# A change to a kernel

A Trainium2 kernel in raw Bass. Each change is traced through the code before it is run; then its result is given, and at the end why.

## The inputs

From the reference program:

~~~python
kernel_name = 'mk_decoder_preln_d1_seqx_r4_07fc2c'
~~~

The reference program's inputs, by name, type and shape:

~~~text
x: float32 [4, 512, 256]
ctx_768: float32 [4, 1024, 192]
mask_BxS2_bf1: bool [4, 1024]
L0_attn_Wq: float32 [256, 1024]
L0_attn_Wk: float32 [256, 1024]
L0_attn_Wv: float32 [256, 1024]
L0_attn_Wo: float32 [1024, 256]
L0_attn_Kq: float32 [16, 64, 64]
L0_attn_Kk: float32 [16, 64, 64]
L0_xattn_Wq: float32 [256, 256]
L0_xattn_Wk: float32 [192, 256]
L0_xattn_Wv: float32 [192, 256]
L0_xattn_Wo: float32 [256, 256]
L0_ffn_gate_w: float32 [256, 8]
L0_ffn_w1: float32 [8, 256, 512]
L0_ffn_b1: float32 [8, 512]
L0_ffn_ln1_g: float32 [8, 512]
L0_ffn_ln1_b: float32 [8, 512]
L0_ffn_w2: float32 [8, 512, 256]
L0_ffn_b2: float32 [8, 256]
L0_ffn_ln_g: float32 [256]
L0_ffn_ln_b: float32 [256]
~~~

## The kernel

This version passes the check below. Parts that the changes do not touch are left out, as marked.

~~~python
from contextlib import ExitStack
import concourse.bass as bass
from concourse import mybir
P = 128
F32 = mybir.dt.float32
BF16 = mybir.dt.bfloat16
I32 = mybir.dt.int32
U32 = mybir.dt.uint32
U8 = mybir.dt.uint8
ALU = mybir.AluOpType
ACT = mybir.ActivationFunctionType
AX_X = mybir.AxisListType.X
B, L, D = 4, 512, 256
T = B * L // P
TB = L // P
KD = D // P
# ... lines 17 to 19 left out
G = 4
# ... lines 21 to 26 left out
    def __init__(self, eng, sem, base=0):
        self.eng, self.sem, self.base, self.n = eng, sem, base, 0
# ... lines 29 to 38 left out
def linear_attention(nc, x, Wq, Wk, Wv, Wo, Kq, Kk, xr):
    with ExitStack() as ctx:
        def sb(name, shape, dt=F32):
            return ctx.enter_context(nc.sbuf_tensor(name, shape, dt))
        def ps(name, shape, dt=F32):
            return ctx.enter_context(nc.psum_tensor(name, shape, dt))
        def sem(name):
            return ctx.enter_context(nc.semaphore("a_" + name))
        ident = sb("a_ident", [P, P])
        causal = sb("a_causal", [P, P])
        w_raw = sb("w_raw", [P, 2, KD, H * HD])
        k_diag = sb("k_diag", [P, 2, H // 2, P])
        w_t = sb("w_t", [P, 2, 4, P])
        w_feat = sb("w_feat", [P, 2, KD, H * HD])
        wv = sb("wv", [P, KD, H * HD])
        wo = sb("wo", [P, H // 2, D])
        stats = sb("a_stats", [P, T, 6])
        mv = sb("a_mv", [P, T, 2])
        rstd = sb("a_rstd", [P, T])
        xn = sb("a_xn", [P, D])
        xT = sb("a_xT", [P, 2, KD, P])
# ... lines 60 to 64 left out
        fT = [sb("kfT", [P, 2, G, P]), sb("qfT", [P, 2, G, P])]
# ... lines 66 to 79 left out
        y_ps = pW[:, 0:D]
        x_ps = pW[:, D:2 * D]
# ... lines 82 to 103 left out
        with nc.Block() as block:
            @block.sync
            def _(sp):
                sp.dma_start(xr[:, :, :], x.rearrange("b (c p) d -> p (b c) d", p=P)).then_inc(s_x, 16)
                for m, w in enumerate((Wk, Wq)):
# ... lines 109 to 115 left out
                sp.dma_start(wv[:, :, :], Wv.rearrange("(k p) n -> p k n", p=P)).then_inc(s_wv, 16)
                sp.dma_start(wo[:, :, :], Wo.rearrange("(k p) n -> p k n", p=P)).then_inc(s_wo, 16)
            @block.gpsimd
            def _(pool):
# ... lines 120 to 128 left out
                def scale(m, t, par):
                    wait(pool, summed[m], t + 1)
                    e = feat[m][:, par].rearrange("p h (s f) -> p (h s) f", s=2)
                    nc.gpsimd.tensor_tensor(e, e, fsum[:, m].unsqueeze(2).broadcast_to([P, 2 * H, HD]),
# ... lines 133 to 147 left out
            def _(pe):
# ... lines 149 to 176 left out
                def x_transposes(t):
                    wait(pe, xn_ready, t + 1)
                    wait(pe, x1_done, t - 2)
                    for k in range(KD):
                        ins = pe.transpose(x_ps[:, P * k:P * k + P], xn[:, P * k:P * k + P], ident[:, :])
                    ins.then_inc(x_tr, 1)
                def project(w, half, par, done):
                    for k in range(KD):
                        ins = pe.matmul(pP[:, 512 * half:512 * half + 512], xT[:, par, k, :],
                                        w[:, k, 512 * half:512 * half + 512],
                                        start=(k == 0), stop=(k == KD - 1))
# ... lines 188 to 208 left out
                def chunk_scores(t, g):
# ... lines 210 to 212 left out
                    for h in range(G):
                        ins = pe.matmul(pA[:, h, :], fT[0][:, g % 2, h, :], fT[1][:, g % 2, h, :],
# ... lines 215 to 223 left out
                def outputs(b, c, g, par):
# ... lines 225 to 230 left out
                    for h in range(G):
                        if c:
                            pe.matmul(o_ps[:, h, :], fT[1][:, g % 2, h, :], state[:, G * g + h, :],
# ... lines 234 to 301 left out
            def _(act):
# ... lines 303 to 310 left out
                def x_copy(t, par):
                    wait(act, x_tr, t + 1)
                    wait(act, v_proj, 2 * (t - 1))
                    nc.scalar.copy(xT[:, par], x_ps.rearrange("p (k n) -> p k n", k=KD)).then_inc(xT_ready, 1)
# ... lines 315 to 325 left out
                def f_copies(t, g):
                    for m in (1, 0):
                        wait(act, f_tr[m], 4 * t + g + 1)
                        wait(act, o_done, 4 * t + g - 1)
                        nc.scalar.copy(fT[m][:, g % 2], pT[m][:, :].rearrange("p (h n) -> p h n", h=G)
# ... lines 331 to 374 left out
            def _(dve):
                own = Chain(dve, s_dve)
                dve.wait_ge(s_x, 16)
                for t in range(T):
                    own.did(nc.vector.bn_stats(stats[:, t, :], xr[:, t, :]))
                own.wait()
                for t in range(T):
                    own.did(nc.vector.bn_aggr(mv[:, t, :], stats[:, t, :]))
# ... lines 383 to 387 left out
                def normalise(t):
                    wait(dve, x_tr, t)
                    nc.vector.tensor_scalar(xn[:, :], xr[:, bass.ds(t, 1), :].rearrange("p a d -> p (a d)"),
# ... lines 391 to 393 left out
                for r in range(ROUNDS):
                    wait(dve, w_mm, r + 1)
                    m, col = r // 4, 2 * P * (r % 4)
                    nc.vector.tensor_copy(
                        w_feat[:, m, :, col:col + 2 * P].rearrange("p k (j n) -> p j k n", j=2),
                        pP[:, 512 * (r % 2):512 * (r % 2) + 512].rearrange("p (j k n) -> p j k n", j=2, k=KD)
                    ).then_inc(w_cp, 1)
                def shift(m, t, half, par, own):
# ... lines 402 to 408 left out
                    nc.vector.tensor_tensor(feat[m][:, par, hs, 0:HD], f,
                                            hi[:, m, hs].unsqueeze(2).broadcast_to([P, H // 2, HD]), ALU.subtract)
                    nc.vector.tensor_tensor(feat[m][:, par, hs, HD:F2],
                                            lo[:, m, hs].unsqueeze(2).broadcast_to([P, H // 2, HD]), f,
# ... lines 413 to 424 left out
                def mask(t, g):
                    wait(dve, a_done, 4 * t + g + 1)
                    wait(dve, o_done, 4 * t + g - 1)
                    nc.vector.tensor_tensor(am[:, g % 2], pA[:, :, :],
                                            causal[:, :].unsqueeze(1).broadcast_to([P, G, P]),
# ... lines 430 to 438 left out
                def normalise_o(t, g, own):
# ... lines 440 to 446 left out
                    nc.vector.tensor_tensor(
                        o_sb[:, 256 * g:256 * g + 256].rearrange("p (h d) -> p h d", h=G),
                        o_ps[:, :, 0:HD], rz[:, :].unsqueeze(2).broadcast_to([P, G, HD]),
                        ALU.mult).then_inc(o_norm, 1)
                def residual(t):
                    wait(dve, y_done, t + 1)
                    xt = xr[:, bass.ds(t, 1), :].rearrange("p a d -> p (a d)")
# ... lines 454 to 467 left out
                mask(0, 0)
                before = own.n
                def batch(b, last):
                    own = Chain(dve, s_dve, DVE_BATCH * b + before)
                    for c in range(TB):
                        t, par = TB * b + c, c % 2
                        has1, has2 = not (last and c == TB - 1), not (last and c >= TB - 2)
                        for g in range(G):
# ... lines 476 to 479 left out
                            if g < G - 1:
                                mask(t, g + 1)
# ... lines 482 to 497 left out
                        if has1:
                            mask(t + 1, 0)
                    assert last or own.n == DVE_BATCH, own.n
                batch(0, False)
                with dve.Fori(1, B - 1) as b:
                    batch(b, False)
                batch(B - 1, True)
CD = 192
CS = CD // 2
M = 1024
JT = M // P
XH, XD = 16, 16
XV = 32
PAIRS = ((0, 0), (0, 1), (1, 0), (1, 1), (0, 2), (2, 0))
AUG = XD * len(PAIRS)
# ... lines 513 to 519 stand in the diff
        def ps(name, shape, dt=F32):
            return ctx.enter_context(nc.psum_tensor(name, shape, dt))
        def sem(name):
            return ctx.enter_context(nc.semaphore("b_" + name))
        ident = sb("b_ident", [P, P])
        ident_h = sb("b_ident_h", [P, P], BF16)
        wq = sb("b_wq", [P, KD, D])
        wo = sb("b_wo", [P, KD, D])
        wk = sb("b_wk", [CS, 2, D])
        wv = sb("b_wv", [CS, 2, D])
        m_col = sb("m_col", [P, B, JT], U8)
        any_on = sb("any_on", [P, B])
        big = sb("big", [P, B])
        q_scale = sb("q_scale", [P, B])
        bias = sb("bias", [P, G, JT])
        last_row = sb("last_row", [P, 1])
        other_rows = sb("other_rows", [P, 1])
        row_gain = sb("row_gain", [P, B])
        row_base = sb("row_base", [P, B])
        q_aug = sb("q_aug", [P, L], BF16)
        mv = sb("b_mv", [P, T, 2])
        rstd = sb("b_rstd", [P, T])
        xn = sb("b_xn", [P, TB, D])
        xT = sb("b_xT", [P, KD, L])
        cx = sb("cx", [P, JT, CD])
        cT = sb("cT", [CS, 2, M])
# ... lines 546 to 553 stand in the diff
        max_rest = sb("max_rest", [P, TB, G])
        max_parts = sb("max_parts", [P, TB, G, XV], BF16)
        pt = sb("pt", [P, 2, G, L])
        ot = sb("ot", [P, L])
        rz = sb("b_rz", [P, TB, G])
        o = sb("b_o", [P, TB, D])
        oT = xT
        m_row = qs[:, 1, 0:4, :].rearrange("p h n -> p (h n)").bitcast(U8).rearrange("p (b m) -> p b m", b=B)
        k_aug = ks[:, 1, 0:B, :]
        pS1 = ps("pS1", [P, 2, M])
        pS2 = ps("pS2", [P, 2, L])
        pO = ps("b_pO", [P, L])
        pM = ps("pM", [P, 512])
        s_wk, s_scale, s_w, s_mask, s_cx, s_id = sem("wk"), sem("scale"), sem("w"), sem("mask"), sem("cx"), sem("ident")
        s_dve, s_act = sem("dve"), sem("act")
        s_z, s_row, s_var, s_std, s_aug = sem("zero"), sem("row"), sem("var"), sem("std"), sem("aug")
        xn_ready = sem("xn")
        filled, emptied = sem("filled"), sem("emptied")
# ... lines 572 to 578 stand in the diff
        s2_done, exp_done, av_done, ot_ready = sem("s2"), sem("exp"), sem("av"), sem("ot")
        N_LOAD = 16 * (len(PAIRS) + 1)
        def small_steps(hg, j, first, last):
            plan = {(0, 2): [("o_turn", 3)] * (not first)}
            for g in range(1, G):
                plan[g, 2] = [("o_turn", g - 1)]
            if not first:
                plan[0, 3], plan[0, 4] = [("oT", 0)], [("oT", 1)]
                plan[0, 5], plan[0, 6] = [("y", 0)], [("y", 1)]
            for g in range(G):
                plan[g, 6] = plan.get((g, 6), []) + [("m_turn", g + 1)] * (g < G - 1 or not last)
            if not last:
                plan[0, 0], plan[0, 1], plan[0, 7], plan[1, 0] = [[("cT", i)] for i in range(4)]
# ... lines 592 to 612 left out
        def steps_of(first, last):
            return sum(len(small_steps(g, j, first, last)) for g in range(G) for j in range(JT))
# ... lines 615 to 623 left out
        with nc.Block() as block:
            @block.sync
            def _(sp):
                def load_cx(b):
                    sp.dma_start(cx[:, :, :], ctx_in[b].rearrange("(j p) c -> p j c", p=P)).then_inc(s_cx, 16)
                def load_k(b, heads, done):
                    for s, pair in enumerate(PAIRS):
                        sp.dma_start(ks[XD * s:XD * s + XD, b % 2, heads],
                                     k_scr[b, pair[1]].rearrange("(h d) n -> d h n", d=XD)[:, heads]).then_inc(done, 16)
                def load_k_aug(b, heads, done):
                    sp.dma_start(ks[AUG:KR, b % 2, heads],
                                 aug_scr[b].unsqueeze(1).broadcast_to([4, heads.stop - heads.start, M])
                                 ).then_inc(done, 16)
                def load_q(b, heads, done):
                    for s, pair in enumerate(PAIRS):
                        sp.dma_start(qs[XD * s:XD * s + XD, b % 2, heads],
                                     q_scr[b, pair[0]].rearrange("(h d) n -> d h n", d=XD)[:, heads]).then_inc(done, 16)
                    sp.dma_start(qs[AUG:KR, b % 2, heads],
                                 q_aug[AUG:KR, :].unsqueeze(1).broadcast_to([4, heads.stop - heads.start, L])
                                 ).then_inc(done, 16)
                def store_k(b):
                    for half in range(2):
                        n = 3 * b + half
                        wait(sp, split_done, 2 * (n + 1))
                        for c in range(3):
                            sp.dma_start(k_scr[b, c].rearrange("(m p) n -> p m n", p=P)[:, :, 512 * half:512 * half + 512],
# ... lines 650 to 652 left out
                def store_q(b):
                    n = 3 * b + 2
                    wait(sp, split_done, 2 * (n + 1))
                    for c in range(3):
                        sp.dma_start(q_scr[b, c].rearrange("(m p) n -> p m n", p=P),
# ... lines 658 to 660 left out
                for w, src in ((wk, Wk), (wv, Wv)):
                    sp.dma_start(w[:, :, :], src.rearrange("(s p) n -> p s n", p=CS)).then_inc(s_wk, 16)
                flat = mask.rearrange("b m -> (b m)").unsqueeze(0)
                sp.dma_start(m_row.rearrange("p b m -> p (b m)"),
                             flat.broadcast_to([P, B * M])).then_inc(s_mask, 16)
                with nc.allow_non_contiguous_dma(reason="4096 bytes of the mask"):
                    sp.dma_start(m_col[:, :, :], mask.rearrange("b (j p) -> p b j", p=P)).then_inc(s_mask, 16)
                for w, src in ((wq, Wq), (wo, Wo)):
# ... lines 669 to 671 left out
                now, later, every = slice(0, G), slice(G, XH), slice(0, XH)
                store_k(0)
                load_k(0, now, first_loaded)
                sp.wait_ge(s_aug, B + 1)
                for b in range(B):
                    sp.dma_start(aug_scr[b], k_aug[AUG:KR, b]).then_inc(aug_stored, 16)
                sp.wait_ge(aug_stored, 16 * B)
                load_k_aug(0, now, first_loaded)
                store_q(0)
                load_q(0, now, first_loaded)
                load_k(0, later, k_loaded)
                load_k_aug(0, later, k_loaded)
                load_q(0, later, q_loaded)
                for b in range(1, B):
                    n = sum(len(small_steps(0, j, b == 1, False)) for j in range(JT)) + 1
                    if b + 1 < B:
                        wait(sp, filled, n + (START if b == 1 else steps_before(b - 1)))
                        load_cx(b + 1)
                    store_k(b)
                    wait(sp, s2_done, G * JT * G * (b - 1))
                    load_k(b, every, k_loaded)
# ... lines 693 to 698 stand in the diff
                pool.memset(last_row[:, :], 0.0).then_inc(s_row, 1)
                pool.wait_ge(s_row, 1)
                pool.affine_select(out=last_row[:, :], in_=last_row[:, :], compare_op=ALU.not_equal, fill=1.0,
                                   base=-(KR - 1), pattern=[[0, 1]], channel_multiplier=1).then_inc(s_row, 1)
                pool.memset(q_aug[:, :], 0.0).then_inc(s_row, 1)
                pool.memset(max_parts[:, :, :, :], 0.0).then_inc(s_z, 1)
                pool.memset(v1[:, :, :, :, XD:XV], 0.0).then_inc(s_z, 1)
                pool.wait_ge(s_z, 2)
                pool.memset(v1[:, :, :, :, XD:XD + 1], 1.0).then_inc(s_z, 1)
                pool.memset(zero[:, :], 0.0).then_inc(s_z, 1)
                pool.wait_ge(s_z, 4)
                def split(b, kind, i, n):
# ... lines 711 to 713 left out
                    nc.gpsimd.tensor_tensor(part[1], rest[:, :], zero[:, :].broadcast_to([P, 512]), ALU.add
# ... lines 715 to 717 left out
                def batch(b, start, first):
                    n = 0
                    for hg in range(G):
                        for j in range(JT):
# ... lines 722 to 729 left out
            def _(pe):
                def small(b, kind, i, n, pM=pM, before=None):
# ... lines 732 to 745 left out
                    elif kind == "v":
                        for q in range(2):
                            j = 2 * i + q
                            for s in range(2):
                                ins = pe.matmul(pM[:, D * q:D * q + D], cT[:, s, P * j:P * j + P],
# ... lines 751 to 757 left out
                    elif kind == "q":
                        pe.wait_ge(s_w, 32)
                        for k in range(KD):
                            ins = pe.matmul(pM[:, :], wq[:, k, P * i:P * i + P], xT[:, k, :],
                                            start=(k == 0), stop=(k == KD - 1))
# ... lines 763 to 775 left out
                    elif kind == "y":
                        for q in range(2):
                            t = 2 * i + q
                            for k in range(KD):
                                ins = pe.matmul(pM[:, D * q:D * q + D], oT[:, k, P * t:P * t + P],
                                                wo[:, k, :], start=(k == 0), stop=(k == KD - 1))
                    ins.then_inc(filled, 1)
                def scores_by_token(b, hg, u):
                    U = 16 * (G * b + hg) + u
                    t, h, slot = u // G, G * hg + u % G, u % 2
                    if isinstance(b, int) and (b, hg, u) == (0, 0, 0):
                        wait(pe, first_loaded, 2 * N_LOAD)
                    elif u == 0 and hg == (1 if isinstance(b, int) and b == 0 else 0):
                        wait(pe, k_loaded, N_LOAD * (b + 1))
                        wait(pe, q_loaded, N_LOAD * (b + 1))
                    wait(pe, max_done, U - 1)
                    par = b % 2
                    for half in range(2):
                        ins = pe.matmul(
                            pS1[:, slot, 512 * half:512 * half + 512],
                            qs[0:KR, bass.ds(par, 1), h, P * t:P * t + P].rearrange("r a n -> r (a n)"),
                            ks[0:KR, bass.ds(par, 1), h, 512 * half:512 * half + 512
                               ].rearrange("r a n -> r (a n)"), start=True, stop=True)
                    ins.then_inc(s1_done, 1)
                def scores_by_context(b, hg, j, i, steps):
                    n = G * (JT * (G * b + hg) + j) + i
# ... lines 802 to 805 left out
                    pe.matmul(pS2[:, i % 2, :],
                              ks[0:KR, bass.ds(par, 1), h, P * j:P * j + P].rearrange("r a n -> r (a n)"),
                              qs[0:KR, bass.ds(par, 1), h, :].rearrange("r a n -> r (a n)"),
                              start=True, stop=True).then_inc(s2_done, 1)
                def weighted_values(b, hg, j):
                    n = G * b + hg
                    wait(pe, exp_done, G * (JT * n + j + 1))
# ... lines 813 to 815 left out
                    for i in range(G):
                        ins = pe.matmul(pO[XV * i:XV * i + XV, :], v1[:, hg, j, i, :], pt[:, j % 2, i, :],
                                        start=(j == 0), stop=(j == JT - 1))
# ... lines 819 to 828 left out
                def batch(b, start, first, last):
                    n = 0
                    for hg in range(G):
                        for j in range(JT):
                            units = score_units(hg, j, last)
                            for i in range(G):
                                scores_by_context(b, hg, j, i, start + n)
                                if i == 1:
# ... lines 837 to 840 left out
                                    elif hg:
                                        weighted_values(b, hg - 1, JT - 1)
                                    elif not first:
                                        weighted_values(b - 1, G - 1, JT - 1)
# ... lines 845 to 857 left out
                weighted_values(B - 1, G - 1, JT - 1)
# ... lines 859 to 861 left out
            def _(act):
# ... lines 863 to 866 left out
                def small(b, kind, i, n, pM=pM):
# ... lines 868 to 895 left out
                    elif kind == "m_turn":
                        bb, g = (b + 1, 0) if i == G else (b, i)
                        act.wait_ge(s_id, 3)
                        for q in range(G // 2):
                            ins = nc.scalar.copy(
                                qs[AUG:KR, bass.ds(bb % 2, 1), G * g + q, :].rearrange("r a n -> r (a n)"),
                                pM[XV * q:XV * q + 4, 0:TB * 64].bitcast(BF16))
                        ins.then_inc(m_copied, 1)
                def exponentials(b, hg, j, between=None):
                    n = JT * (G * b + hg) + j
# ... lines 906 to 908 left out
                    for i in range(G):
                        wait(act, s2_done, G * n + i + 1)
# ... lines 911 to 914 left out
                def values_copy(n):
                    wait(act, av_done, JT * n)
# ... lines 917 to 920 left out
                def batch(b, start, first, last):
                    n = 0
                    for hg in range(G):
                        for j in range(JT):
# ... lines 925 to 944 left out
            def _(dve):
                own = Chain(dve, s_dve)
                def small(b, kind, i, n, own, pM=pM, first_batch=False):
# ... lines 948 to 965 left out
                    elif kind == "o_turn":
# ... lines 967 to 970 left out
                        nc.vector.tensor_tensor(
                            o[:, :, G * XD * i:G * XD * i + G * XD].rearrange("p t (h d) -> p t h d", h=G),
                            turned[:, :, :, 0:XD], rz[:, :, :].unsqueeze(3).broadcast_to([P, TB, G, XD]),
                            ALU.mult).then_inc(emptied, 1)
                    elif kind == "m_turn":
                        wait(dve, filled, n + 1)
                        bb, g = (b + 1, 0) if i == G else (b, i)
                        for q in range(G // 2, G):
                            if q == G - 1:
                                wait(dve, m_copied, G * b + i + 1)
                            ins = nc.vector.tensor_copy(
                                qs[AUG:KR, bass.ds(bb % 2, 1), G * g + q, :].rearrange("r a n -> r (a n)"),
                                pM[XV * q:XV * q + 4, 0:TB * 64].bitcast(BF16))
                        ins.then_inc(emptied, 1)
                    elif kind == "y":
                        wait(dve, filled, n + 1)
                        xt = xr[:, bass.ds(TB * b + 2 * i, 2), :]
                        nc.vector.tensor_tensor(xt, xt, pM[:, :].rearrange("p (t d) -> p t d", t=2),
                                                ALU.add).then_inc(emptied, 1)
                def normalise(b):
                    for t in range(TB):
                        ins = nc.vector.tensor_scalar(
                            xn[:, t, :], xr[:, bass.ds(TB * b + t, 1), :].rearrange("p a d -> p (a d)"),
# ... lines 994 to 996 left out
                for t in range(T):
                    own.did(nc.vector.bn_stats(stats[:, t, :], xr[:, t, :]))
                own.wait()
                for t in range(T):
                    own.did(nc.vector.bn_aggr(mv[:, t, :], stats[:, t, :]))
# ... lines 1002 to 1035 left out
                def place(b, hg):
                    wait(dve, av_done, JT * (G * (b - 1) + hg + 1))
# ... lines 1038 to 1065 left out
                def batch(b, start, first, last, own):
                    n, t_next = 0, 0
                    for hg in range(G):
                        for j in range(JT):
# ... lines 1070 to 1089 left out
                            if last and 1 <= hg and t_next < T - TB:
                                if t_next == 0:
                                    wait(dve, emptied, start + n)
                                nc.vector.bn_stats(stats[:, t_next, :], xr[:, t_next, :])
# ... lines 1094 to 1106 left out
                with dve.Fori(1, B - 1) as b:
                    own = owned(b)
                    batch(b, steps_before(b), False, False, own)
                    assert own.n == OWN_MIDDLE, own.n
                own = owned(B - 1)
                n = batch(B - 1, steps_before(B - 1), False, True, own)
                for q, (kind, i, bank, _done) in enumerate(FINISH):
                    small(B - 1, kind, i, n + q, own, bank)
                wait(dve, emptied, n + len(FINISH))
                for t in range(T - TB, T):
                    own.did(nc.vector.bn_stats(stats[:, t, :], xr[:, t, :]))
E_, FH = 8, 512
TE = T * E_
# ... lines 1120 to 1126 stand in the diff
        def ps(name, shape, dt=F32):
            return ctx.enter_context(nc.psum_tensor("c_" + name, shape, dt))
        def sem(name):
            return ctx.enter_context(nc.semaphore("c_" + name))
        ident = sb("ident", [P, P])
# ... lines 1132 to 1140 stand in the diff
        lnb = sb("lnb", [P, D])
        gate = sb("gate", [P, KD, 32])
        f = sb("f", [P, T, D])
        mv = sb("mv", [P, T, 2])
        rstd = sb("rstd", [P, T])
        fT = sb("fT", [P, KD, B * L])
        lgT = sb("lgT", [P, 512])
        g1 = sb("g1", [P, T, E_])
        g2 = sb("g2", [P, T, E_])
        eq = sb("eq", [P, T, E_])
        sel = sb("sel", [P, 2, T, E_])
        both = sb("both", [P, T, E_])
        rank = sb("rank", [P, T, E_])
# ... lines 1154 to 1166 left out
        top = sb("top", [P, 2, T])
# ... lines 1168 to 1181 left out
        rows_i = sb("rows_i", [P, SLOTS], I32)
        from_rows = sb("from_rows", [P, SLOTS])
        to_rows = sb("to_rows", [P, SLOTS])
        from_now = sb("from_now", [P, 4], I32)
        to_now = sb("to_now", [P, 2], I32)
        xs = sb("xs", [P, 4, D])
        xsT = sb("xsT", [P, 2, KD, P])
        h = sb("h", [P, 2, FH])
        hst = sb("hst", [P, 2, 6])
        hmv = sb("hmv", [P, 2, 2])
        hrs = sb("hrs", [P, 2, 1])
        hT = sb("hT", [P, 2, KH, P])
# ... lines 1194 to 1202 stand in the diff
        pX = [ps("pX0", [P, 512]), ps("pX1", [P, 512])]
        pH = [ps("pH0", [P, 512]), ps("pH1", [P, 512])]
# ... lines 1205 to 1211 stand in the diff
        lt_done, g_ready, g_exp, both_ready, rank_done = sem("lt"), sem("g"), sem("gexp"), sem("both"), sem("rank")
        f_stored, hot_ready, pairs_done, tab_ready = sem("f_stored"), sem("hot"), sem("pairs"), sem("tab")
        maps_ready, xr_ready = sem("maps"), sem("xr")
        def two(name):
            return [sem(name + "0"), sem(name + "1")]
        xs_in, xs_t, xsT_ready = [sem(f"xs_in{j}") for j in range(4)], two("xs_t"), two("xsT")
        h_done, h_read, h_var, h_rstd, h_norm = two("h"), two("h_read"), two("h_var"), two("h_rstd"), two("h_norm")
        h_t, hT_ready, gb_now = two("h_t"), two("hT"), two("gb_now")
        y_done, y_ready, y_out = two("y"), two("ys"), two("y_out")
        y_in = [sem(f"y_in{i}") for i in range(4)]
        spread_ready, a_done, a_stats, a_used, a_std, o_ready, o_out = sem("spread"), sem("a"), sem("a_st"), sem("a_used"), sem("a_std"), sem("o"), sem("o_out")
        OWN_TILE = 2
# ... lines 1224 to 1230 left out
                step(0, j)
            slot_rounds(engine, step)
        def slot_rounds(engine, step):
            with engine.Fori(1, ROUNDS - 1) as i:
                for j in range(4):
                    step(i, j)
            for j in range(4):
                step(ROUNDS - 1, j)
        def exists(i, j):
            return not isinstance(i, int) or 0 <= 4 * i + j < SLOTS
        with nc.Block() as block:
            @block.sync
# ... lines 1243 to 1253 stand in the diff
                for k in range(KH):
                    sp.dma_start(w2_sb[:, :, k, :], w2[:, P * k:P * k + P, :].rearrange("e p d -> p e d")
                                 ).then_inc(s_w2, 16)
                sp.dma_start(b2_sb[:, :, :].rearrange("p e h -> p (e h)"),
                             b2.rearrange("e h -> (e h)").unsqueeze(0).broadcast_to([P, E_ * D])).then_inc(s_par, 16)
                for t, v in ((lng, ln_g), (lnb, ln_b)):
                    sp.dma_start(t[:, :], v.unsqueeze(0).broadcast_to([P, D])).then_inc(s_ln, 16)
                sp.wait_ge(f_stored, 16 * B)
                for par in range(2):
                    sp.wait_ge(y_out[par], 16 * (SLOTS // 2))
                for t in range(T):
                    if t >= 4:
                        wait(sp, a_done, t - 3)
                    sp.dma_start(y[:, t % 4], y_rows[2 * P * t:2 * P * t + 2 * P, :].rearrange("(p k) d -> p k d", k=2)
                                 ).then_inc(y_in[t % 4], 16)
            @block.gpsimd
            def _(pool):
                pool.memset(gate[:, :, :], 0.0).then_inc(s_gz, 1)
# ... lines 1272 to 1274 left out
                nc.gpsimd.tensor_tensor(rstd[:, :], rstd[:, :], half[:, :].broadcast_to([P, T]), ALU.pow
# ... lines 1276 to 1287 left out
                pool.iota(spare_i[:, :], pattern=[[P, SLOTS]], base=2 * B * L + 1, channel_multiplier=1
                          ).then_inc(s_k, 1)
                pool.wait_ge(s_ln, 32)
                pool.wait_ge(f_ready, T)
                nc.gpsimd.tensor_tensor(xr[:, :, :], xr[:, :, :], lnb[:, :].unsqueeze(1).broadcast_to([P, T, D]),
                                        ALU.add).then_inc(xr_ready, 1)
                def gather(i, j):
                    pool.indirect_dma_start(
                        out=xs[:, j, :], out_offset=None, in_=f_rows,
                        in_offset=bass.IndirectOffsetOnAxis(ap=from_now[:, j:j + 1].bitcast(U32), axis=0)
                    ).then_inc(xs_in[j], 16)
                def scatter(i, j):
# ... lines 1300 to 1302 left out
                    pool.indirect_dma_start(
                        out=y_rows, out_offset=bass.IndirectOffsetOnAxis(
# ... lines 1305 to 1326 left out
            def _(pe):
# ... lines 1328 to 1336 left out
                pe.wait_ge(s_gate, 16)
                pe.wait_ge(t_copied, T // 2)
                for k in range(KD):
                    for q in range(B):
                        ins = pe.matmul(pH[0][32 * q:32 * q + 32, :], gate[:, k, :], fT[:, k, L * q:L * q + L],
                                        start=(k == 0), stop=(k == KD - 1))
                ins.then_inc(lg_done, 1)
                pe.wait_ge(lg_copied, 1)
                for c in range(TB):
                    ins = pe.transpose(pH[1][:, P * c:P * c + P], lgT[:, P * c:P * c + P], ident[:, :])
                ins.then_inc(lt_done, 1)
                pe.wait_ge(both_ready, 1)
                pe.wait_ge(s_k, 4)
                sel_2d = both[:, :, :].rearrange("p t e -> p (t e)")
                pe.matmul(pT[0][:, 0:TE], earlier[:, :], sel_2d, start=True, stop=True).then_inc(rank_done, 1)
                pe.matmul(pT[1][:, 0:TE], ones[:, :], sel_2d, start=True, stop=True).then_inc(rank_done, 1)
                pe.wait_ge(hot_ready, 1)
                for n in range(PICKS):
                    ins = pe.matmul(pT[0][:, 0:2 * SLOTS], at_lane[:, n, :], numbers[:, n, :],
# ... lines 1356 to 1362 stand in the diff
                    wait(pe, xsT_ready[par], nth(i, j))
                    for k in range(KD):
                        ins = pe.transpose(pX[par][:, P * k:P * k + P], xs[:, j, P * k:P * k + P], ident[:, :])
                    ins.then_inc(xs_t[par], 1)
                def up(i, j):
                    par = j % 2
                    e = pe.value_load(s_tab[0:1, bass.ds(4 * i + j, 1)], min_val=0, max_val=E_ - 1)
                    wait(pe, xsT_ready[par], nth(i, j) + 1)
                    wait(pe, h_read[par], nth(i, j))
                    for k in range(KD):
                        ins = pe.matmul(pH[par][:, :], xsT[:, par, k, :],
                                        w1_sb[:, bass.ds(e, 1), k, :].rearrange("p a h -> p (a h)"),
                                        start=(k == 0), stop=(k == KD - 1))
                    ins.then_inc(h_done[par], 1)
                def h_transposes(i, j):
# ... lines 1378 to 1380 left out
                    for k in range(KH):
                        ins = pe.transpose(pT[par][:, P * k:P * k + P], h[:, par, P * k:P * k + P], ident[:, :])
                    ins.then_inc(h_t[par], 1)
                def down(i, j):
# ... lines 1385 to 1388 left out
                    for k in range(KH):
                        ins = pe.matmul(pY[par][:, 0:D], hT[:, par, k, :],
                                        w2_sb[:, bass.ds(e, 1), k, :].rearrange("p a d -> p (a d)"),
                                        start=(k == 0), stop=(k == KH - 1))
# ... lines 1393 to 1405 left out
                pe.wait_ge(s_w2, 16 * KH)
# ... lines 1407 to 1420 left out
                    ins.then_inc(a_done, 1)
            @block.scalar
            def _(act):
                for n in range(T // 2):
                    wait(act, t_done, n + 1)
                    nc.scalar.copy(fT[:, :, 2 * P * n:2 * P * n + 2 * P].rearrange("p k (t n) -> p t k n", t=2),
                                   pX[n % 2][:, :].rearrange("p (t k n) -> p t k n", t=2, k=2)
                                   ).then_inc(t_copied, 1)
                for b in range(B):
                    wait(act, f_ready, TB * (b + 1))
                    act.dma_start(f_rows[L * b:L * b + L, :].rearrange("(c p) d -> p c d", p=P),
                                  f[:, TB * b:TB * b + TB, :]).then_inc(f_stored, 16)
                act.wait_ge(lg_done, 1)
# ... lines 1434 to 1440 stand in the diff
                    wait(act, h_done[par], nth(i, j))
                    nc.scalar.copy(xsT[:, par], pX[par][:, 0:D].rearrange("p (k n) -> p k n", k=KD)
                                   ).then_inc(xsT_ready[par], 1)
                def gelu(i, j):
                    par = j % 2
                    wait(act, gb_now[par], nth(i, j) + 1)
                    wait(act, y_done[par], nth(i, j))
                    wait(act, h_t[par], nth(i, j) + 1)
                    for k in range(KH):
                        ins = nc.scalar.activation(hT[:, par, k, :], pT[par][:, P * k:P * k + P], ACT.Gelu,
                                                   bias=gbn[:, par, 1, k:k + 1], scale=gbn[:, par, 0, k:k + 1])
                    ins.then_inc(hT_ready[par], 1)
# ... lines 1453 to 1465 left out
                def store(t):
                    act.wait_ge(o_ready, t + 1)
                    act.dma_start(out[t // TB, P * (t % TB):P * (t % TB) + P, :], acc[:, t, :]).then_inc(o_out, 16)
# ... lines 1469 to 1482 left out
            def _(dve):
# ... lines 1484 to 1487 left out
                for t in range(T):
                    own.did(nc.vector.bn_aggr(mv[:, t, :], stats[:, t, :]))
# ... lines 1490 to 1492 left out
                for t in range(T):
                    nc.vector.tensor_scalar(f[:, t, :], xr[:, t, :], mv[:, t, 0:1], rstd[:, t:t + 1],
# ... lines 1495 to 1505 left out
                nc.vector.tensor_tensor(g1[:, :, :], g1[:, :, :], tmp[:, :].unsqueeze(2).broadcast_to([P, T, E_]),
# ... lines 1507 to 1509 left out
                for c in range(2):
                    did(nc.vector.tensor_reduce(top[:, c, :], g[:, :, :], AX_X, ALU.max))
                    did(nc.vector.tensor_tensor(eq[:, :, :], g[:, :, :],
                                                top[:, c, :].unsqueeze(2).broadcast_to([P, T, E_]), ALU.is_equal))
                    did(nc.vector.tensor_tensor(eq[:, :, :], eq[:, :, :],
                                                order[:, :].unsqueeze(1).broadcast_to([P, T, E_]), ALU.mult))
                    did(nc.vector.tensor_reduce(tmp[:, :], eq[:, :, :], AX_X, ALU.max))
                    did(nc.vector.tensor_tensor(sel[:, c], eq[:, :, :],
                                                tmp[:, :].unsqueeze(2).broadcast_to([P, T, E_]), ALU.is_equal))
# ... lines 1519 to 1526 left out
                own.did(nc.vector.tensor_tensor(top[:, :, :], top[:, :, :],
                                                tmp[:, :].unsqueeze(1).broadcast_to([P, 2, T]), ALU.mult))
# ... lines 1529 to 1553 left out
                did(nc.vector.tensor_tensor(rank[:, 1:T, :], rank[:, 1:T, :],
                                            y_base[:, :].unsqueeze(1).broadcast_to([P, T - 1, E_]), ALU.add))
# ... lines 1556 to 1563 left out
                own.did(nc.vector.tensor_tensor(at_tile, hi_2d.unsqueeze(2).broadcast_to([P, PICKS, SLOTS]),
                                                slot[:, :].unsqueeze(1).broadcast_to([P, PICKS, SLOTS]), ALU.is_equal))
                own.did(nc.vector.tensor_tensor(at_lane, lo_2d.unsqueeze(2).broadcast_to([P, PICKS, P]),
                                                lanes[:, :].unsqueeze(1).broadcast_to([P, PICKS, P]), ALU.is_equal))
                own.wait()
                own.did(nc.vector.tensor_tensor(numbers[:, :, 0:SLOTS], at_tile,
                                                of_tile[:, :].unsqueeze(2).broadcast_to([P, PICKS, SLOTS]), ALU.mult))
                own.wait()
                nc.vector.tensor_tensor(numbers[:, :, SLOTS:2 * SLOTS], at_tile,
                                        of_lane[:, :].unsqueeze(2).broadcast_to([P, PICKS, SLOTS]), ALU.mult
                                        ).then_inc(hot_ready, 1)
                did(nc.vector.tensor_tensor(over[:, :, :], slot[:, :].unsqueeze(2).broadcast_to([P, SLOTS, E_]),
                                            end.unsqueeze(1).broadcast_to([P, SLOTS, E_]), ALU.is_ge))
                did(nc.vector.tensor_reduce(s_exp[:, :], over[:, :, :], AX_X, ALU.add))
                nc.vector.tensor_scalar(s_tab[:, :], s_exp[:, :], float(E_ - 1), None, ALU.min).then_inc(tab_ready, 1)
                dve.wait_ge(pairs_done, 1)
                did(nc.vector.tensor_copy(pair[:, :], pT[0][:, 0:SLOTS]))
                did(nc.vector.tensor_tensor(pair[:, :], pair[:, :], pT[0][:, SLOTS:2 * SLOTS], ALU.add))
                did(nc.vector.tensor_scalar(rows_i[:, :], pair[:, :], -1.0, 0.0, ALU.add, ALU.max))
                did(nc.vector.tensor_scalar(rows_i[:, :], rows_i[:, :], 1, None, ALU.logical_shift_right))
                nc.vector.tensor_copy(from_now[:, :], rows_i[:, 0:4]).then_inc(maps_ready, 1)
                own.did(nc.vector.tensor_copy(from_rows[:, :], rows_i[:, :]))
                did(nc.vector.scalar_tensor_tensor(unused[:, :], pair[:, :], 0.0, spare[:, :], ALU.is_equal, ALU.mult))
                nc.vector.scalar_tensor_tensor(to_rows[:, :], pair[:, :], -1.0, unused[:, :], ALU.add, ALU.add
# ... lines 1588 to 1594 stand in the diff
                    wait(dve, h_done[par], nth(i, j) + 1)
                    wait(dve, h_t[par], nth(i, j))
                    nc.vector.tensor_tensor(h[:, par, :], pH[par][:, :],
                                            b1_sb[:, bass.ds(e, 1), :].rearrange("p a h -> p (a h)"),
                                            ALU.add).then_inc(h_read[par], 1)
                    wait(dve, h_read[par], nth(i, j) + 1)
                    own.did(nc.vector.bn_stats(hst[:, par, :], h[:, par, :]))
                    wait(dve, hT_ready[par], nth(i, j))
                    own.wait()
                    nc.vector.tensor_scalar(gbn[:, par, :, :], gb[:, :, bass.ds(e, 1), :].rearrange("p g a k -> p g (a k)"),
                                            1.0, None, ALU.mult).then_inc(gb_now[par], 1)
                    own.did(nc.vector.bn_aggr(hmv[:, par, :], hst[:, par, :]))
                    if exists(i, j + 3) and (not isinstance(i, int) or 4 * i + j > 0):
# ... lines 1608 to 1618 left out
                def third(i, j):
# ... lines 1620 to 1625 left out
                    nc.vector.tensor_tensor(ys[:, par, :], pY[par][:, 0:D],
# ... lines 1627 to 1640 left out
                dve.wait_ge(s_ln, 32)
                dve.wait_ge(xr_ready, 1)
                own = Chain(dve, s_dve, before + OWN_TILE * SLOTS)
                def statistics(n):
                    for t in range(4 * n, 4 * n + 4):
                        wait(dve, a_done, t + 1)
                        own.did(nc.vector.bn_stats(stats[:, t, :], pC[t % 8]))
                    own.wait()
                    for t in range(4 * n, 4 * n + 4):
                        own.did(nc.vector.bn_aggr(mv[:, t, :], stats[:, t, :]))
# ... lines 1651 to 1653 left out
                def finish(n):
                    wait(dve, a_std, n + 1)
                    own.did(nc.vector.reciprocal(rstd[:, 4 * n:4 * n + 4], rstd[:, 4 * n:4 * n + 4]))
                    for t in range(4 * n, 4 * n + 4):
                        nc.vector.scalar_tensor_tensor(acc[:, t, :], pC[t % 8], mv[:, t, 0:1], lng[:, :],
                                                       ALU.subtract, ALU.mult).then_inc(a_used, 1)
                    own.wait()
                    for t in range(4 * n, 4 * n + 4):
                        wait(dve, a_used, t + 1)
                        nc.vector.scalar_tensor_tensor(acc[:, t, :], acc[:, t, :], rstd[:, t:t + 1], xr[:, t, :],
                                                       ALU.mult, ALU.add).then_inc(o_ready, 1)
                for n in range(T // 4):
                    statistics(n)
                    if n:
                        finish(n - 1)
                finish(T // 4 - 1)
def decoder_layer(nc, x, ctx_in, mask, a_wq, a_wk, a_wv, a_wo, a_kq, a_kk, x_wq, x_wk, x_wv, x_wo,
                  gate_w, w1, b1, ln1_g, ln1_b, w2, b2, ln_g, ln_b, out):
    k_scr = nc.dram_tensor("k_scr", (B, 3, D, M), BF16).ap()
    q_scr = nc.dram_tensor("q_scr", (B, 3, D, L), BF16).ap()
    aug_scr = nc.dram_tensor("aug_scr", (B, 4, M), BF16).ap()
    f_rows = nc.dram_tensor("f_rows", (B * L, D), F32).ap()
# ... lines 1676 to 1683 stand in the diff
        'L0_ffn_b2', 'L0_ffn_ln_g', 'L0_ffn_ln_b']
_OUTS = [((B, L, D), 'float32')]
def kernel(**inputs):
    import numpy as _np
    import concourse.bacc as _bacc
    from concourse import mybir as _mybir
    from concourse.bass_utils import run_bass_kernel_spmd as _run
    nc = _bacc.Bacc("TRN2", target_bir_lowering=False, num_devices=1)
    arrays, args = {}, []
    for name in _INS:
        a = _np.ascontiguousarray(inputs[name])
        if a.dtype.kind == "b":
            a = a.view(_np.uint8)
# ... lines 1697 to 1705 left out
~~~

## The check

Each version is built for the chip and then run in the instruction-level simulator with its race detector on. The run must end, and the outputs must be finite and agree with the reference within bounds. A version can fail by a data race, a semaphore race, a deadlock, NaN or inf, wrong values, a read of memory that it has not written, or a refusal by the build. The simulator fills memory that was never written with NaN and refuses most reads of bytes that still belong to an earlier tile.

## Change 1, to the kernel above

~~~diff
--- before.py
+++ after.py
@@ -513,7 +513,8 @@
 KR = AUG + 4
 MASKED = 1e30
 NG = B * G
-def cross_attention(nc, ctx_in, mask, Wq, Wk, Wv, Wo, k_scr, q_scr, aug_scr, xr, stats):
+def cross_attention(nc, ctx_in, mask, Wq, Wk, Wv, Wo, k_scr, q_scr, aug_scr, xr, stats, ks, qs,
+                    w1, b1, w1_sb, b1_sb):
     with ExitStack() as ctx:
         def sb(name, shape, dt=F32):
             return ctx.enter_context(nc.sbuf_tensor(name, shape, dt))
@@ -546,8 +547,6 @@
         rest = sb("rest", [P, 512])
         zero = sb("b_zero", [P, 1])
         parts = sb("parts", [P, 2, 3, 2, 512], BF16)
-        ks = sb("ks", [P, 2, XH, M], BF16)
-        qs = sb("qs", [P, 2, XH, L], BF16)
         v_new = sb("v_new", [P, G, JT, G * XD])
         v1 = sb("b_v1", [P, G, JT, G, XV])
         neg_max = sb("neg_max", [P, 2, TB, G])
@@ -572,7 +571,7 @@
         head_done, rounded, split_done = sem("head"), sem("rounded"), sem("split")
         stored = [sem("k0_stored"), sem("k1_stored"), sem("q_stored")]
         aug_stored = sem("aug_stored")
-        first_loaded, k_loaded, q_loaded = sem("first_loaded"), sem("k_loaded"), sem("q_loaded")
+        next_loaded, first_loaded, k_loaded, q_loaded = sem("next_loaded"), sem("first_loaded"), sem("k_loaded"), sem("q_loaded")
         placed = sem("placed")
         s1_done, max_done = sem("s1"), sem("max")
         m_ready, m_copied = sem("m_ready"), sem("m_copied")
@@ -693,6 +692,13 @@
                     load_k_aug(b, every, k_loaded)
                     store_q(b)
                     load_q(b, every, q_loaded)
+                sp.wait_ge(s2_done, G * JT * G * (B - 1))
+                for k in range(KD):
+                    sp.dma_start(w1_sb[:, :, k, :], w1[:, P * k:P * k + P, :].rearrange("e p h -> p e h")
+                                 ).then_inc(next_loaded, 16)
+                sp.dma_start(b1_sb[:, :, :].rearrange("p e h -> p (e h)"),
+                             b1.rearrange("e h -> (e h)").unsqueeze(0).broadcast_to([P, E_ * FH])).then_inc(next_loaded, 16)
+                sp.wait_ge(next_loaded, 16 * (KD + 1))
             @block.gpsimd
             def _(pool):
                 make_identity(pool, ident[:, :], s_id)
@@ -1120,7 +1126,8 @@
 KH = FH // P
 PICKS = 2 * T
 SLOTS = 2 * T + E_
-def experts(nc, gate_w, w1, b1, ln1_g, ln1_b, w2, b2, ln_g, ln_b, f_rows, y_rows, xr, stats, out):
+def experts(nc, gate_w, ln1_g, ln1_b, w2, b2, ln_g, ln_b, f_rows, y_rows, xr, stats, w1_sb, b1_sb, w2_sb,
+            out):
     with ExitStack() as ctx:
         def sb(name, shape, dt=F32):
             return ctx.enter_context(nc.sbuf_tensor("c_" + name, shape, dt))
@@ -1132,9 +1139,6 @@
         earlier = sb("earlier", [P, P])
         ones = sb("ones", [P, P])
         half = sb("half", [P, 1])
-        w1_sb = sb("w1", [P, E_, KD, FH])
-        w2_sb = sb("w2", [P, E_, KH, D])
-        b1_sb = sb("b1", [P, E_, FH])
         b2_sb = sb("b2", [P, E_, D])
         gb = sb("gb", [P, 2, E_, KH])
         lng = sb("lng", [P, D])
@@ -1194,9 +1198,9 @@
         gbn = sb("gbn", [P, 2, 2, KH])
         ys = sb("ys", [P, 2, D])
         y = sb("y", [P, 4, 2, D])
-        acc = sb("acc", [P, T, D])
         spread = sb("spread", [P, 4, 2, P])
-        acc_2d, y_2d = acc[:, :, :].rearrange("p t d -> p (t d)"), y[:, :, :, :].rearrange("p a k d -> p (a k d)")
+        acc = fT[:, :, :].rearrange("p k n -> p (k n)").rearrange("p (t d) -> p t d", t=T)
+        acc_2d, y_2d = fT[:, :, :].rearrange("p k n -> p (k n)"), y[:, :, :, :].rearrange("p a k d -> p (a k d)")
         at_lane = acc_2d[:, 0:PICKS * P // 2].bitcast(BF16).rearrange("p (n l) -> p n l", n=PICKS)
         at_tile = acc_2d[:, PICKS * P // 2:PICKS * P // 2 + PICKS * SLOTS].rearrange("p (n s) -> p n s", n=PICKS)
         numbers = y_2d[:, 0:PICKS * SLOTS].bitcast(BF16).rearrange("p (n s) -> p n s", n=PICKS)
@@ -1205,7 +1209,7 @@
         pT = [ps("pT0", [P, 512]), ps("pT1", [P, 512])]
         pY = [ps("pY0", [P, 512]), ps("pY1", [P, 512])]
         pC = [bank[:, 0:D] for bank in pX + pH + pT + pY]
-        s_gate, s_w1, s_w2, s_par, s_ln = sem("gate"), sem("w1"), sem("w2"), sem("par"), sem("ln")
+        s_gate, s_w2, s_par, s_ln = sem("gate"), sem("w2"), sem("par"), sem("ln")
         s_id, s_k, s_gz, s_dve = sem("ident"), sem("consts"), sem("gate0"), sem("dve")
         s_var, s_rstd, f_ready = sem("var"), sem("rstd"), sem("f")
         t_done, t_copied, lg_done, lg_copied = sem("t_done"), sem("t_copied"), sem("lg"), sem("lg_copied")
@@ -1243,11 +1247,6 @@
             def _(sp):
                 sp.wait_ge(s_gz, 1)
                 sp.dma_start(gate[:, :, 0:E_], gate_w.rearrange("(k p) e -> p k e", p=P)).then_inc(s_gate, 16)
-                for k in range(KD):
-                    sp.dma_start(w1_sb[:, :, k, :], w1[:, P * k:P * k + P, :].rearrange("e p h -> p e h")
-                                 ).then_inc(s_w1, 16)
-                sp.dma_start(b1_sb[:, :, :].rearrange("p e h -> p (e h)"),
-                             b1.rearrange("e h -> (e h)").unsqueeze(0).broadcast_to([P, E_ * FH])).then_inc(s_par, 16)
                 with nc.allow_non_contiguous_dma(reason="two vectors of each expert, by hidden unit"):
                     for i, v in enumerate((ln1_g, ln1_b)):
                         sp.dma_start(gb[:, i], v.rearrange("e (c p) -> p e c", p=P)).then_inc(s_par, 16)
@@ -1356,7 +1355,6 @@
                                     start=(n == 0), stop=(n == PICKS - 1))
                 ins.then_inc(pairs_done, 1)
                 pe.wait_ge(tab_ready, 1)
-                pe.wait_ge(s_w1, 16 * KD)
                 def x_transposes(i, j):
                     par = j % 2
                     wait(pe, xs_in[j], 16 * (i + 1))
@@ -1434,7 +1432,7 @@
                 nc.scalar.copy(lgT[:, :], pH[0][:, :]).then_inc(lg_copied, 1)
                 act.wait_ge(g_ready, 1)
                 nc.scalar.activation(g1[:, :, :], g1[:, :, :], ACT.Exp).then_inc(g_exp, 1)
-                act.wait_ge(s_par, 64)
+                act.wait_ge(s_par, 48)
                 def x_copy(i, j):
                     par = j % 2
                     wait(act, xs_t[par], nth(i, j) + 1)
@@ -1588,7 +1586,7 @@
                                                ).then_inc(maps_ready, 1)
                 dve.wait_ge(maps_ready, 2)
                 dve.wait_ge(tab_ready, 1)
-                dve.wait_ge(s_par, 64)
+                dve.wait_ge(s_par, 48)
                 def first(i, j, own):
                     par = j % 2
                     e = dve.value_load(s_tab[0:1, bass.ds(4 * i + j, 1)], min_val=0, max_val=E_ - 1)
@@ -1676,8 +1674,14 @@
     y_rows = nc.dram_tensor("y_rows", (2 * B * L + SLOTS * P, D), F32).ap()
     with nc.sbuf_tensor("xr", [P, T, D], F32) as xr, nc.sbuf_tensor("stats", [P, T, 6], F32) as stats:
         linear_attention(nc, x, a_wq, a_wk, a_wv, a_wo, a_kq, a_kk, xr)
-        cross_attention(nc, ctx_in, mask, x_wq, x_wk, x_wv, x_wo, k_scr, q_scr, aug_scr, xr, stats)
-        experts(nc, gate_w, w1, b1, ln1_g, ln1_b, w2, b2, ln_g, ln_b, f_rows, y_rows, xr, stats, out)
+        with nc.sbuf_tensor("ks", [P, 2, XH, M], BF16) as ks, nc.sbuf_tensor("qs", [P, 2, XH, L], BF16) as qs:
+            w1_sb = ks[:, 0].rearrange("p h n -> p (h n)").bitcast(F32).rearrange("p (e k h) -> p e k h", e=E_, k=KD)
+            w2_sb = ks[:, 1].rearrange("p h n -> p (h n)").bitcast(F32).rearrange("p (e k d) -> p e k d", e=E_, k=KH)
+            b1_sb = qs[:, 0].rearrange("p h n -> p (h n)").bitcast(F32).rearrange("p (e h) -> p e h", e=E_)
+            cross_attention(nc, ctx_in, mask, x_wq, x_wk, x_wv, x_wo, k_scr, q_scr, aug_scr, xr, stats, ks, qs,
+                            w1, b1, w1_sb, b1_sb)
+            experts(nc, gate_w, ln1_g, ln1_b, w2, b2, ln_g, ln_b, f_rows, y_rows, xr, stats,
+                    w1_sb, b1_sb, w2_sb, out)
 _INS = ['x', 'ctx_768', 'mask_BxS2_bf1', 'L0_attn_Wq', 'L0_attn_Wk', 'L0_attn_Wv', 'L0_attn_Wo',
         'L0_attn_Kq', 'L0_attn_Kk', 'L0_xattn_Wq', 'L0_xattn_Wk', 'L0_xattn_Wv', 'L0_xattn_Wo',
         'L0_ffn_gate_w', 'L0_ffn_w1', 'L0_ffn_b1', 'L0_ffn_ln1_g', 'L0_ffn_ln1_b', 'L0_ffn_w2',
~~~

### Trace

1. The diff, hunk by hunk.
- `cross_attention` takes `ks, qs, w1, b1, w1_sb, b1_sb`; its own `ks` and `qs` allocations go.
- A semaphore `next_loaded` is added there.
- The end of its SP stream gains a wait on `s2_done`, three loads into `w1_sb` and `b1_sb`, and a wait on `next_loaded`.
- `experts` receives `w1_sb, b1_sb, w2_sb`; those allocations go, with `s_w1`, its loads and its PE wait.
- `acc` becomes a view of `fT`; so does `acc_2d`.
- Two `s_par` waits go from 64 to 48.
- `decoder_layer` allocates `ks` and `qs` around both calls and makes the three views.

2. Shapes of the views. `ks[:, 0]` is 16 x 1024 = 16384 bf16, or 8192 fp32 per partition; `w1_sb` needs E_ x KD x FH = 8 x 2 x 512 = 8192. `ks[:, 1]` gives the same 8192 and `w2_sb` needs 8 x 4 x 256 = 8192. `qs[:, 0]` is 16 x 512 = 8192 bf16, or 4096 fp32, and `b1_sb` needs 8 x 512 = 4096. The halves start at byte 0 or 32768 of the tensor, so fp32 alignment holds. The bitcast goes from 2 to 4 bytes on a unit-step merged dimension of even length. Printed passing lines bitcast only downward or at equal size, so this direction is a small open point, though the layout makes it well defined. `w1_sb[:, :, k, :]` is [P, 8, 512], matching `w1[:, P*k:P*k+P, :]` as "p e h". `E_` and `FH` are module globals, set before the function is called.

3. Space. In `experts`, 32 + 32 + 16 KiB of weights and 16 KiB of `acc` go, 96 KiB in all; `ks` (64 KiB) and `qs` (32 KiB) now stay, also 96 KiB. In `cross_attention` the same two tensors only move outward. `linear_attention` runs before they are allocated. No growth.

4. Can the `w1_sb` load overwrite `ks[:, 0]` while scores still read it? The added line is `sp.wait_ge(s2_done, G * JT * G * (B - 1))`, 4 x 8 x 4 x 3 = 384. Each `scores_by_context` matmul increments `s2_done` once, 128 per batch, so 384 is met when batches 0, 1 and 2 have finished their context scores. Batch 0 and batch 2 use parity 0; batch 3 uses parity 1. Could a `scores_by_token` of batch 2 be later? Its group's row maxima feed that group's context scores, so it comes earlier in the PE stream. The Trainium skill states that matmuls start and complete in program order on TensorE, so the 384th increment covers these reads too. Token scores for batch 3 that run ahead use `par = b % 2` with b = 3, parity 1. The reads are closed by the 384.

5. Writers of the parity-0 halves. `load_k(2)`, `load_k_aug(2)` and `load_q(2)` land before PE passes `wait(pe, k_loaded, N_LOAD * (b + 1))` and the `q_loaded` twin, 112 x 3 = 336 at b = 2. The batch-3 loads cannot inflate that count: they wait for `s2_done` 256, which batch 1 finishes, and batch 2's first token scores have their slot ahead of batch 1's last context scores; this is unchanged code in any case. For `load_q(3)` and `load_k(3)` the target is parity 1. So the new DMAs follow the old ones through PE to SP.

6. Does a later `m_turn` write `qs[:, 0]` over `b1`? It writes `qs[AUG:KR, bb % 2, ...]`, with bb = b + 1 when i == G, else b. In batch 2, i = 1 to 3 gives bb = 2, parity 0, at (hg, j) = (0,6), (1,6), (2,6), ahead of the context scores of groups 1 to 3 that read them; i = 4 gives bb = 3, parity 1. In batch 3 the plan has `* (g < G - 1 or not last)`, so i = 1 to 3 only, bb = 3, parity 1. The exact wait before each group's context scores is in lines left out, but this consumer reads those very rows and its wait is untouched. `m_row` lies in `qs[:, 1]` and `k_aug` in `ks[:, 1]`. Nothing writes parity 0 after 384.

7. Arrival of the weights. Three DMAs increment `next_loaded` by 16 each; the wait is `16 * (KD + 1)` = 48, the full total. The Trainium skill says only the full count means that all data have landed when DMAs share a semaphore; 48 is that full count. SP's stream in this block ends there, and no other engine waits on SP later in the printed order, so there is no new cycle: PE reaches 384 without any of these loads, having had batch 3's loads issued before.

8. Crossing from one block to the next. `up` reads `w1_sb` on PE with no wait of its own now, and `first` reads `b1_sb` on DVE. The SP cannot leave the first block before 48, and the second block follows its end. The same boundary already orders `xr`, `stats` and the reused SBUF of the released stack, and these depend on all engines having left. `w2_sb` occupies `ks[:, 1]`, read by batch 3; it is loaded by SP in the second block, after that boundary, and the PE wait `pe.wait_ge(s_w2, 16 * KH)` remains.

9. Count of `s_par`. Remaining increments: two `gb` vectors, 32, and `b2_sb`, 16, making 48. Formerly `b1` made 64. Both printed waits ask 48, the complete sum. No printed `s_w1` use remains.

10. `acc` on `fT`: size KD x B x L = 2 x 2048 = 4096 fp32, and T x D = 16 x 256 = 4096. `fT` is defined above the view. The first new writes are `at_tile` and `at_lane` on DVE: 2048 words for `at_lane`, then 32 x 40 = 1280, up to 3328 of 4096. Can they hit `fT` while the gate matmuls read it? ACT copies fill `fT` up to `t_copied` 8; PE waits for that, runs the gate matmuls, `lg_done`, waits for `lg_copied`, then transposes `lgT` and increments `lt_done`. DVE's selection works from these logits, and the picks go on to `hi_2d` and `lo_2d`, so its writes depend on `lt_done`; the DVE line with that wait is left out. No later printed line reads `fT`: `up` uses `xsT` from gathered rows.

11. The late life of `acc`. `finish` writes `acc[:, t, :]` after the slots, long after PE's `pairs_done` read of `at_lane`; DVE waited for `pairs_done`. The stores read `acc` after `o_ready`. These are unchanged apart from the address, and `fT` has no use then.

12. Operands. `w1_sb[:, bass.ds(e, 1), k, :]` is now a dynamic slice of a view instead of a tensor; its steps are 1024 words per e and 512 per k, as before. All 128 partitions are written by the DMAs, so no row beyond KR = 100 is left unwritten.

13. Weighing. The riskiest new access is the load of `w1` over `ks[:, 0]` during batch 3, closed by the wait for 384 and the parity of batch 3. The rest of the doubt is the widening bitcast and any unseen wait. The forecast is that the version passes.

Verdict before the run: it passes the check (chance of passing: 87 in 100).

### Result

The version passed the check.

## Why change 1 passed

A near version was refused by the build:

~~~text
AssertionError: ran out of SBUF while allocating tensor c_acc (dt.float32[128, 16, 256]); need 16384B, have 15488B (base=213856, top=229344)
  line 1706, in kernel: decoder_layer(nc, *args)
  line 1683, in decoder_layer: experts(nc, gate_w, ln1_g, ln1_b, w2, b2, ln_g, ln_b, f_rows, y_rows, xr, stats,
  line 1201, in experts: acc = sb("acc", [P, T, D])
  line 1133, in sb: return ctx.enter_context(nc.sbuf_tensor("c_" + name, shape, dt))
~~~

From that version to this one:

~~~diff
--- before.py
+++ after.py
@@ -1199,7 +1199,7 @@
         ys = sb("ys", [P, 2, D])
         y = sb("y", [P, 4, 2, D])
-        acc = sb("acc", [P, T, D])
         spread = sb("spread", [P, 4, 2, P])
-        acc_2d, y_2d = acc[:, :, :].rearrange("p t d -> p (t d)"), y[:, :, :, :].rearrange("p a k d -> p (a k d)")
+        acc = fT[:, :, :].rearrange("p k n -> p (k n)").rearrange("p (t d) -> p t d", t=T)
+        acc_2d, y_2d = fT[:, :, :].rearrange("p k n -> p (k n)"), y[:, :, :, :].rearrange("p a k d -> p (a k d)")
         at_lane = acc_2d[:, 0:PICKS * P // 2].bitcast(BF16).rearrange("p (n l) -> p n l", n=PICKS)
         at_tile = acc_2d[:, PICKS * P // 2:PICKS * P // 2 + PICKS * SLOTS].rearrange("p (n s) -> p n s", n=PICKS)
~~~

The place most easily broken is SBUF space in `experts`. Holding `ks` (65536 B) and `qs` (32768 B) across both calls adds 98304 B per partition. Dropping `w1_sb`, `w2_sb` and `b1_sb` returns 32768 + 32768 + 16384 = 81920 B, 16384 B short. The line `acc = fT[:, :, :].rearrange("p k n -> p (k n)").rearrange("p (t d) -> p t d", t=T)` recovers exactly that: 16 x 256 fp32 is 16384 B, and `fT` holds 2 x 2048 fp32, the same size.

The near version differs only in still calling `acc = sb("acc", [P, T, D])` and taking `acc_2d` from it; its message says "need 16384B, have 15488B (base=213856, top=229344)", 896 B short. Without it, `spread` (4096 B) ends at 217952. The deciding rule, that allocations must stay below the top, comes from the message. The Trainium skill's SBUF page gives 224 KiB (229376 B) active per partition, of which about 208 KiB is usable after the DMA-descriptor scratch. The message's top is an end address, 32 B below 229376; the message does not show where the scratch lies, so the two need not disagree.

Sharing holds in time because `fT` is last read in the printed code by the gate matmuls, and `at_lane` and `at_tile`, 3328 of 4096 words, derive from their logits. The load of `w1` over `ks[:, 0]` waits for 384 `s2_done`, when batch 3 reads only parity 1.

The trace in hindsight. Step 3 decided it: 96 KiB leaves and 96 KiB stays, and its count includes the 16 KiB of `acc` whose absence from that sum is the near version's failure. Step 10 rested on a left-out DVE wait for `lt_done`; step 6 on a left-out wait before the context scores; step 5 partly on PE order in left-out lines; step 8 assumed that the second block starts after the first ends. The pass settles for the build and the simulator the widening bitcast doubted in step 2 and these orderings. A run on the chip: not run.

To carry over. When tensors are kept alive across two phases to be reused as views, total the bytes per partition of the later phase, what is added against what is dropped. For each buffer aliased to close the gap, check that its last reader precedes the new first writer.
